# A change to a kernel

A Trainium2 kernel in raw Bass. Each change is traced through the code before it is run; then its result is given, and at the end why.

## The inputs

The reference program's inputs, by name, type and shape:

~~~text
x: float32 [6250, 256]
src: int32 [100000]
dst: int32 [100000]
L0_gnn_W_layer: float32 [256, 256]
L0_gnn_b_layer: float32 [256]
L0_gnn_w_a1: float32 [1, 256]
L0_gnn_b_a1: float32 [1]
L0_gnn_w_a2: float32 [1, 256]
L0_gnn_b_a2: float32 [1]
L0_mix_wq: float32 [256, 256]
L0_mix_bq: float32 [256]
L0_mix_wk: float32 [256, 256]
L0_mix_bk: float32 [256]
L0_mix_wv: float32 [256, 256]
L0_mix_bv: float32 [256]
L0_mix_wo: float32 [256, 256]
L0_mix_bo: float32 [256]
L0_ffn_W_fx: float32 [256, 512]
L0_ffn_b_fx: float32 [512]
L0_ffn_W_x: float32 [256, 512]
L0_ffn_b_x: float32 [512]
L0_ffn_W_slice: float32 [64, 64]
L0_ffn_b_slice: float32 [64]
L0_ffn_W_q: float32 [64, 64]
L0_ffn_W_k: float32 [64, 64]
L0_ffn_W_v: float32 [64, 64]
L0_ffn_W_out: float32 [512, 256]
L0_ffn_b_out: float32 [256]
L0_ffn_temperature: float32 [1, 8, 1, 1]
~~~

## The kernel

This version passes the check below. Parts that the changes do not touch are left out, as marked.

~~~python
from contextlib import ExitStack
import concourse.bass as bass
from concourse import mybir
F32 = mybir.dt.float32
I32 = mybir.dt.int32
BF16 = mybir.dt.bfloat16
U8 = mybir.dt.uint8
ALU = mybir.AluOpType
ACT = mybir.ActivationFunctionType
AX = mybir.AxisListType.X
N = 6250
D = 256
E = 100000
R = 125
T = N // R
DC = D // 128
EP = 125
EJ = E // EP
TW = D + 2
Q = 17
CH = Q * 128
ITEMS = T + E // CH + 1
U = 3
TAIL = T % U or U
ITEMS += (TAIL - ITEMS) % U
MIN_ROUNDS, MAX_ROUNDS = (T - TAIL) // U, (ITEMS - TAIL) // U
NOBODY = 200
CHUNKS = (0, 80, 240, 480, EJ)
CW = max(hi - lo for lo, hi in zip(CHUNKS, CHUNKS[1:]))
H = 5
TA = 26
SB = 40
HEADS = 8
HD = D // HEADS
FH = 8
G = 64
INNER = FH * G
IC = INNER // 128
EPS = 1e-5
LN_EPS = 1e-5
NORM_EPS = 1e-6
SLICE_SCALE = G ** -0.5
class Arena:
    def __init__(self, tensor, start, end):
        self.tensor, self.at, self.end = tensor, start, end
    def take(self, partitions, *shape, dtype=F32):
        n = 1
        for s in shape:
            n *= s
        words = n if dtype in (F32, I32) else (n + 1) // 2 if dtype == BF16 else (n + 3) // 4
        assert self.at + words <= self.end, (self.at, words, self.end)
        ap = self.tensor[0:partitions, self.at:self.at + words]
        self.at += words
        if dtype != F32:
            ap = ap.bitcast(dtype)
        if len(shape) == 2:
            ap = ap.rearrange("p (a b) -> p a b", a=shape[0])
        if len(shape) == 3:
            ap = ap.rearrange("p (a b c) -> p a b c", a=shape[0], b=shape[1])
        return ap
def bass_gps(nc, x, src, dst, gnn_W, gnn_b, gnn_wa1, gnn_ba1, gnn_wa2, gnn_ba2,
# ... lines 62 to 64 left out
    with ctx:
        def sem(name):
            return ctx.enter_context(nc.semaphore(name))
        def row(v):
            return v.rearrange("(a d) -> a d", a=1)
        bank = [ctx.enter_context(nc.psum_tensor(f"bank{i}", [128, 512], F32)) for i in range(8)]
        X = ctx.enter_context(nc.sbuf_tensor("X", [R, T, D], F32))
        BIG_W = T * INNER
        REST_W = 14400
        big = ctx.enter_context(nc.sbuf_tensor("big", [128, BIG_W], F32))
        rest = ctx.enter_context(nc.sbuf_tensor("rest", [128, REST_W], F32))
        table = nc.dram_tensor("node_table", [N, TW], F32, kind="Internal").ap()
        slots = nc.dram_tensor("edge_slots", [(ITEMS) * CH, 2], I32, kind="Internal").ap()
# ... lines 78 to 80 left out
        iota_r = keep.take(128, 128)
# ... lines 82 to 86 left out
        WT = keep.take(128, DC, D)
# ... lines 88 to 90 left out
        with ExitStack() as _:
# ... lines 92 to 143 left out
            QT = b.take(128, DC, N)
            wq, wk, wv, wo = (b.take(128, DC, D) for _ in range(4))
            W = b.take(128, DC, D)
# ... lines 147 to 156 left out
            M = b.take(128, DC, D)
            B = b.take(128, DC, 128)
# ... lines 159 to 169 left out
            with nc.Block() as block:
                @block.sync
                def _(sp):
# ... lines 173 to 179 left out
                    for lo, hi in ((0, 112), (112, R)):
                        sp.dma_start(X[lo:hi], xv[lo:hi]).then_inc(x_in, 16)
                    def chunked(w):
                        return w.rearrange("(c p) n -> p c n", p=128)
                    def column(v):
                        return v.rearrange("(c p) -> p c", p=128)
# ... lines 186 to 239 left out
                def _(pe):
# ... lines 241 to 278 left out
                    def turn(t, u):
                        pe.wait_ge(xn_done, t + 1)
                        for c in range(DC):
                            mm = pe.transpose(bank[0][:, c * R:(c + 1) * R], xn[:, u, c * 128:(c + 1) * 128],
                                              ident[0:R, 0:R])
                        mm.then_inc(xnT_psum, 1)
                    def project(t, u, ahead):
                        pe.wait_ge(xnT_done, t + 1)
                        pe.wait_ge(av_done, 2 * t)
# ... lines 288 to 341 left out
                    def norms(t, u):
                        for c in range(DC):
                            mm = pe.matmul(bank[3 * u][:, c * R:(c + 1) * R], B[:, c, :], QT[:, c, bass.ds(t * R, R)],
                                           start=True, stop=True)
                        mm.then_inc(norm_psum, 1)
                    def mix(t):
                        pe.wait_ge(mixed, t)
                        pe.wait_ge(qn_done, t + 1)
                        for c in range(DC):
                            pe.matmul(bank[1][0:R, 0:D], qn[:, c, :], M[:, c, :], start=c == 0, stop=False)
                        pe.matmul(bank[1][0:R, 0:D], ones[0:1, 0:R], bo, start=False, stop=True).then_inc(mix_psum, 1)
                    norms(0, 0)
                    with pe.Fori(0, T // 2 - 1) as k:
# ... lines 355 to 368 left out
                def _(act):
# ... lines 370 to 378 left out
                    for c, (lo, hi) in enumerate(zip(CHUNKS[:-1], CHUNKS[1:-1])):
                        with act.Fori(0, T // H) as k:
                            for h in range(H):
                                t = H * k + h
                                act.wait_ge(scanned_s, c * T + t + 1)
                                act.copy(first[:, bass.ds(t, 1)], scanned[:, h, hi - lo - 1:hi - lo]).then_inc(carried, 1)
                    act.wait_ge(stats_done, 1)
                    act.activation(rstd, var, ACT.Sqrt).then_inc(std_done, 1)
                    def turned(t, u):
                        act.wait_ge(xnT_psum, t + 1)
                        act.copy(xnT[:, u].rearrange("p c r -> p (c r)"), bank[0][:, 0:DC * R]).then_inc(xnT_done, 1)
                    def k_and_q(t, u, ahead):
                        if ahead:
                            act.wait_ge(q_psum, t)
# ... lines 393 to 409 left out
                def _(dve):
                    n = [0]
                    def step(ins):
                        n[0] += 1
                        ins.then_inc(rk, 1)
                        dve.wait_ge(rk, n[0])
# ... lines 416 to 425 left out
                    dve.memset(signs[:, 0:1], float(EJ)).then_inc(to_count, 1)
                    dve.tensor_scalar(below, iota_r[0:EP, 0:TA], -1.0, -0.5, ALU.mult, ALU.add).then_inc(to_count, 1)
                    with dve.Fori(0, (T - TA) // 2) as k:
                        for half in range(2):
# ... lines 430 to 448 left out
                    for c, (lo, hi) in enumerate(zip(CHUNKS, CHUNKS[1:])):
                        w = hi - lo
                        tiles = tile_f[:, lo:hi]
                        if c:
                            dve.wait_ge(carried, c * T)
                        with dve.Fori(0, T // H) as k:
                            g = c * T + H * k
                            dve.wait_ge(picked, g)
                            for h in range(H):
                                dve.tensor_scalar(masks[:, h, 0:w], tiles, iota_r[0:EP, bass.ds(H * k + h, 1)], None,
                                                  ALU.is_equal).then_inc(masked, 1)
                            if hi < EJ:
                                dve.wait_ge(carried, g)
                            for h in range(H):
                                dve.wait_ge(masked, g + (h + 1))
                                dve.tensor_tensor_scan(scanned[:, h, 0:w], one_row[:, 0:w], masks[:, h, 0:w],
                                                       first[:, bass.ds(H * k + h, 1)], ALU.mult,
                                                       ALU.add).then_inc(scanned_s, 1)
                            for h in range(H):
# ... lines 468 to 471 left out
                        dve.wait_ge(chunk_psum, c + 1)
                        dve.tensor_copy(place[:, lo:hi], bank[4 + c % 2][0:EP, 0:w]
                                        ).then_inc(place_ready, w // (2 * SB))
                    step(dve.tensor_tensor(cmp, begun.unsqueeze(1).to_broadcast([EP, ITEMS, T]),
                                           iota2[0:EP].unsqueeze(2).to_broadcast([EP, ITEMS, T]), ALU.is_le))
                    step(dve.tensor_reduce(item_row, cmp, AX, ALU.add))
                    dve.memset(is_same[:, 0:1], 0.0).then_inc(flags, 1)
                    dve.memset(is_last[:, 0:1], 0.0).then_inc(flags, 1)
                    dve.memset(item_tile[:, 0:1], 0).then_inc(flags, 1)
                    dve.tensor_tensor(is_same[:, 1:ITEMS], item_row[:, 1:ITEMS], item_row[:, 0:ITEMS - 1],
                                      ALU.is_equal).then_inc(flags, 1)
                    dve.tensor_tensor(is_last[:, 1:ITEMS], item_row[:, 0:ITEMS - 1], item_row[:, 1:ITEMS],
                                      ALU.is_lt).then_inc(flags, 1)
# ... lines 485 to 518 left out
                    def normalise(t, u):
                        dve.tensor_scalar(xn[:, u, 0:D], X[:, t, :], rstd[:, bass.ds(t, 1)], shift[:, bass.ds(t, 1)],
                                          ALU.mult, ALU.add).then_inc(xn_done, 1)
# ... lines 522 to 540 left out
                    with dve.Fori(0, T // 2 - 1) as k:
                        for u in range(2):
                            t = 2 * k + u
                            dve.wait_ge(table_out[1 - u], 16 * k + (16 if u else 0))
                            dve.wait_ge(kx_psum, t)
                            normalise(t + 1, 1 - u)
# ... lines 547 to 568 left out
                    def inverses(t, u):
                        dve.wait_ge(norm_psum, t + 1)
                        dve.wait_ge(qn_done, t)
                        dve.tensor_scalar(qr.rearrange("p c r -> p (c r)"), bank[3 * u][:, 0:DC * R], NORM_EPS, None,
                                          ALU.add).then_inc(norm_eps, 1)
                        dve.wait_ge(norm_eps, t + 1)
                        dve.reciprocal(qr, qr).then_inc(norm_inv, 1)
                    def divide(t):
                        dve.wait_ge(norm_inv, t + 1)
                        dve.tensor_tensor(qn, QT[:, :, bass.ds(t * R, R)], qr, ALU.mult).then_inc(qn_done, 1)
                    def add(t):
                        dve.wait_ge(mix_psum, t + 1)
                        dve.tensor_tensor(X[:, t, :], X[:, t, :], bank[1][0:R, 0:D], ALU.add).then_inc(mixed, 1)
# ... lines 582 to 600 left out
        WL = a.take(128, DC, INNER)
        bL = a.take(R, INNER)
        after_stats = a.at
        with ExitStack() as _:
            b = Arena(big, 0, BIG_W)
            Gt = b.take(128, U, Q * TW)
            V = b.take(128, U, Q, R)
            own_T = b.take(R, Q * 128, dtype=BF16)
            item = a.take(128, U, Q * 2, dtype=I32)
            score, local = a.take(128, U, Q), a.take(128, U, Q)
            most = a.take(128, R)
            WxT, Wx = a.take(G, FH, D), a.take(128, DC, INNER)
            Wsl, bx, bsl, temp = a.take(G, G), a.take(G, FH), a.take(128, G), a.take(128, FH)
            fw_in, fw_psum, fw_done = sem("fw_in"), sem("fw_psum"), sem("fw_done")
            old, new, zn, zo, mo, fade, keepf = (a.take(R, 1) for _ in range(7))
            base = a.take(R, T)
            cm = a.take(R, 2)
            left = a.take(R, 2)
            parts = a.take(R, 3, 2, dtype=BF16)
            ident16 = a.take(128, 128, dtype=BF16)
            cm_e = a.take(128, Q, 2)
            z, weight = a.take(128, Q), a.take(128, Q)
            AGG = a.take(R, D + 1)
            An, AnT, flagT = a.take(R, D + 1), a.take(128, DC, R), a.take(1, R)
            sinv = a.take(R, 1)
            GROUPS = [range(g, min(g + 4, Q)) for g in range(0, Q, 4)]
            NG = len(GROUPS)
            PARTS = [range(8), range(8, Q)]
            assert NG == 5
            bT, bMost, bCM, bAgg, bAnT, bOut = (0, 1, 2), 3, 4, 5, 7, 6
            item_in, half_gathered, rest_gathered, half_used, used = ([sem(f"{n}{u}") for u in range(U)] for n in (
                "item_in", "half_gathered", "rest_gathered", "half_used", "used"))
            (s_set, s_score, s_v, s_most, s_mostT, s_small, s_fade, s_turned, s_cm, s_cme, s_z, s_exp, s_w, s_agg, s_an,
             s_anT, s_anTc, s_out, s_x, s_stat, s_fin) = (sem(n) for n in (
                 "set_up", "scored", "v_built", "most_done", "most_turned", "small_step", "fade_done", "own_turned",
                 "cm_psum", "cm_copied", "z_step", "exp_done", "w_built", "agg_step", "an_step", "anT_psum", "anT_copied",
                 "out_psum", "x_added", "stat_done", "final_step"))
            v_turned, marked, s_temp = sem("v_turned"), sem("marked"), sem("temp_step")
            mark = a.take(1, 1)
            SM, SZ, SA = 13, 4, 3
            with nc.Block() as block:
                @block.sync
                def _(sp):
                    with nc.allow_non_contiguous_dma(reason="columns of small vectors"):
                        sp.dma_start(Wx, W_x.rearrange("(c p) n -> p c n", p=128)).then_inc(fw_in, 16)
                        sp.dma_start(Wsl, W_slice).then_inc(fw_in, 16)
                        sp.dma_start(bx, b_x.rearrange("(h j) -> j h", h=FH)).then_inc(fw_in, 16)
                        sp.dma_start(bsl, row(b_slice).to_broadcast([128, G])).then_inc(fw_in, 16)
                        sp.dma_start(temp, temperature.rearrange("a h b c -> (a b c) h").to_broadcast([128, FH])
                                     ).then_inc(fw_in, 16)
                    more = sp.value_load(rounds, min_val=MIN_ROUNDS, max_val=MAX_ROUNDS)
                    view = slots.rearrange("(c p q) w -> c p (q w)", p=128, q=Q)
                    def load(i, u):
                        sp.wait_ge(s_score, 3 * i)
                        sp.dma_start(item[:, u, :], view[bass.ds(i, 1)].rearrange("c p f -> (c p) f")
                                     ).then_inc(item_in[u], 16)
                    with sp.Fori(0, more) as k:
                        for u in range(U):
                            load(U * k + u, u)
                    for u in range(TAIL):
                        load(U * more + u, u)
                @block.gpsimd
                def _(pool):
                    more = pool.value_load(rounds, min_val=MIN_ROUNDS, max_val=MAX_ROUNDS)
                    def gather(k, u):
                        for part, (freed, gathered) in enumerate(((half_used, half_gathered), (used, rest_gathered))):
                            pool.wait_ge(freed[u], k + 1)
                            pool.wait_ge(marked, 2 * (U * k + u) + part)
                            pool.tensor_tensor(mark, iota_r[0:1, 0:1], iota_r[0:1, 0:1], ALU.add).then_inc(marked, 1)
                            if part == 0:
                                pool.wait_ge(item_in[u], 16)
                                pool.sem_clear(item_in[u])
                            for q in PARTS[part]:
                                pool.indirect_dma_start(
                                    Gt[:, u, q * TW:(q + 1) * TW], None, table,
# ... lines 676 to 683 left out
                def _(pe):
# ... lines 685 to 697 left out
                    for h in range(FH):
                        mm = pe.matmul(bank[6][:, h * G:(h + 1) * G], bx[:, h:h + 1].to_broadcast([G, 128]), Wsl,
                                       start=True, stop=True)
                    mm.then_inc(fw_psum, 1)
                    pe.wait_ge(fw_done, 8)
                    bank16 = [bank[i][0:R, 0:256].bitcast(BF16) for i in bT]
                    def upper(ap):
                        return ap.bitcast(BF16).rearrange("p (r w) -> p r w", w=2)[:, :, 1]
                    pe.wait_ge(s_set, 4)
                    def turn(i, u):
                        free = [NG * i + NG - 1, NG * i + NG, NG * i + NG, NG * i + NG + 1, NG * i + NG + 2]
                        for g, qs in enumerate(GROUPS):
                            pe.wait_ge(s_turned, free[g])
                            pe.wait_ge(s_v, Q * i + (qs[-1] + 1))
                            for j, q in enumerate(qs):
                                mm = pe.transpose(bank16[g % 3][:, j * 128:(j + 1) * 128], upper(V[:, u, q, :]), ident16)
                            mm.then_inc(v_turned, 1)
                    def turn_largest(i):
                        pe.wait_ge(s_most, i + 1)
                        pe.transpose(bank[bMost][0:R, 0:128], most, ident).then_inc(s_mostT, 1)
                    def spread(i):
                        pe.wait_ge(s_turned, NG * i + 2 * NG)
                        pe.wait_ge(s_small, SM * i + SM)
                        pe.wait_ge(s_cme, i)
                        for q in range(Q):
                            mm = pe.matmul(bank[bCM][:, 6 * q:6 * q + 6], own_T[:, q * 128:(q + 1) * 128],
                                           parts.rearrange("p s w -> p (s w)"), start=True, stop=True)
                        mm.then_inc(s_cm, 1)
                    def into_x(i):
                        pe.wait_ge(s_an, SA * i + SA)
                        pe.wait_ge(s_anTc, 2 * i)
                        for c in range(DC):
                            pe.transpose(bank[bAnT][:, c * R:(c + 1) * R], An[:, c * 128:(c + 1) * 128], ident[0:R, 0:R])
                        pe.transpose(bank[bAnT][0:1, 256:256 + R], An[:, D:D + 1], ident[0:R, 0:R]).then_inc(s_anT, 1)
                    def out_x(i):
                        pe.wait_ge(s_anTc, 2 * i + 2)
                        pe.wait_ge(s_x, i)
                        for c in range(DC):
                            pe.matmul(bank[bOut][0:R, 0:D], AnT[:, c, :], WT[:, c, :], start=c == 0, stop=False)
                        pe.matmul(bank[bOut][0:R, 0:D], flagT, gb_row, start=False, stop=True).then_inc(s_out, 1)
                    def sum_edges(i, u, groups):
                        for qs in groups:
                            pe.wait_ge(s_w, Q * (i + 1) + (qs[-1] + 1))
                            for q in qs:
                                mm = pe.matmul(bank[bAgg][0:R, 0:D + 1], V[:, u, q, :],
                                               Gt[:, u, q * TW:q * TW + D + 1], start=q == 0, stop=q == Q - 1)
                            if qs[-1] == PARTS[0][-1]:
                                mm.then_inc(half_used[u], 1)
                            if qs[-1] == Q - 1:
                                mm.then_inc(used[u], 1)
                    def step(i, u, ahead):
                        spread(i)
                        if ahead:
                            turn(i + 1, (u + 1) % U)
                        into_x(i)
                        out_x(i)
                        if ahead:
                            turn_largest(i + 1)
                        sum_edges(i, u, GROUPS)
# ... lines 757 to 767 left out
                def _(act):
                    more = act.value_load(rounds, min_val=MIN_ROUNDS, max_val=MAX_ROUNDS)
                    def turned(i):
                        act.wait_ge(s_cm, i)
                        for g, qs in enumerate(GROUPS):
                            w = 128 * len(qs)
                            act.wait_ge(v_turned, NG * i + (g + 1))
                            act.activation(own_T[:, g * 512:g * 512 + w], bank[bT[g % 3]][0:R, 0:256].bitcast(BF16)[:, 0:w],
                                           ACT.Sign).then_inc(s_turned, 1)
                    def turn_sums(i):
                        act.wait_ge(s_anT, i + 1)
                        act.wait_ge(s_out, i)
                        act.copy(AnT.rearrange("p c r -> p (c r)"), bank[bAnT][:, 0:DC * R]).then_inc(s_anTc, 1)
                        act.copy(flagT, bank[bAnT][0:1, 256:256 + R]).then_inc(s_anTc, 1)
                    def step(i, u, ahead):
                        act.wait_ge(s_small, SM * i + SM)
                        act.activation(fade, mo, ACT.Exp).then_inc(s_fade, 1)
                        if ahead:
                            turned(i + 1)
                        turn_sums(i)
                        act.wait_ge(s_z, SZ * i + SZ)
                        act.activation(weight, z, ACT.Exp).then_inc(s_exp, 1)
                    turned(0)
                    with act.Fori(0, more) as k:
# ... lines 792 to 797 left out
                def _(dve):
# ... lines 799 to 805 left out
                    dve.memset(Gt[:, U - 1], 0.0).then_inc(s_set, 1)
                    dve.memset(z, 0.0).then_inc(s_w, Q)
                    dve.memset(cm_e, 0.0).then_inc(s_set, 1)
                    dve.memset(AGG, 0.0).then_inc(s_fin, 1)
# ... lines 810 to 822 left out
                    dve.wait_ge(fw_psum, 2)
                    def heads(p):
                        return temp[0:p].unsqueeze(2).to_broadcast([p, FH, G])
                    def split(ap):
                        return ap.rearrange("p (h g) -> p h g", h=FH)
                    for c in range(DC):
                        dve.tensor_tensor(split(WL[:, c, :]), split(bank[4 + c][:, :]), heads(128), ALU.mult).then_inc(fw_done, 1)
                    dve.tensor_tensor(split(bL), split(bank[6][0:R, :]), bsl[0:R].unsqueeze(1).to_broadcast([R, FH, G]),
                                      ALU.add).then_inc(fw_done, 1)
                    dve.wait_ge(fw_done, 7)
                    dve.tensor_tensor(split(bL), split(bL), heads(R), ALU.mult).then_inc(fw_done, 1)
                    dve.wait_ge(fw_done, 8)
                    def add_sums(i, done, count):
                        dve.wait_ge(done, count)
                        dve.scalar_tensor_tensor(AGG, AGG, keepf, bank[bAgg][0:R, 0:D + 1], ALU.mult,
                                                 ALU.add).then_inc(s_an, 1)
                        dve.wait_ge(s_an, SA * i + 1)
                        dve.tensor_scalar(sinv, AGG[:, D:D + 1], 1e-30, None, ALU.max).then_inc(s_agg, 1)
                        dve.wait_ge(s_agg, i + 1)
                        dve.reciprocal(sinv, sinv).then_inc(s_an, 1)
                        dve.wait_ge(s_an, SA * i + 2)
                        dve.wait_ge(s_anT, i)
                        dve.tensor_scalar(An, AGG, sinv, None, ALU.mult).then_inc(s_an, 1)
                    def add_x(i):
                        tile = dve.value_load(item_tile[0:1, bass.ds(i, 1)], min_val=0, max_val=T - 1)
                        dve.wait_ge(s_out, i + 1)
                        dve.scalar_tensor_tensor(X[:, tile, :], bank[bOut][0:R, 0:D], is_last[:, bass.ds(i, 1)],
                                                 X[:, tile, :], ALU.mult, ALU.add).then_inc(s_x, 1)
                        dve.wait_ge(s_x, i + 1)
                        dve.bn_stats(stats2[:, tile, :], X[:, tile, :]).then_inc(s_stat, 1)
                    def build(i, u, k):
                        rows = Gt[:, u, :].rearrange("p (q w) -> p q w", q=Q)
                        for part, gathered in enumerate((half_gathered, rest_gathered)):
                            lo, hi = PARTS[part][0], PARTS[part][-1] + 1
                            dve.wait_ge(gathered[u], 16 * (hi - lo) * (k + 1))
                            dve.tensor_scalar(score[:, u, lo:hi], rows[:, lo:hi, D + 1], a2min, None,
                                              ALU.subtract).then_inc(s_score, 1)
                            if part == 0:
                                dve.tensor_copy(local[:, u, :], item[:, u, :].rearrange("p (q w) -> p q w", w=2)[:, :, 1]
                                                ).then_inc(s_score, 1)
                            dve.wait_ge(s_score, 3 * (i + U - 1) + 2 + part)
                            for q in PARTS[part]:
                                dve.tensor_scalar(V[:, u, q, :], iota_r[:, 0:R], local[:, u, q:q + 1],
                                                  score[:, u, q:q + 1], ALU.is_equal, ALU.mult).then_inc(s_v, 1)
                    def largest(i, u):
                        dve.wait_ge(s_v, Q * i + Q)
                        dve.wait_ge(s_mostT, i)
                        dve.tensor_reduce(most, V[:, u].rearrange("p q r -> p r q"), AX, ALU.max).then_inc(s_most, 1)
                    def maxima(i):
                        def small(j, ins):
                            ins.then_inc(s_small, 1)
                            dve.wait_ge(s_small, SM * i + j)
                        tile = dve.value_load(item_tile[0:1, bass.ds(i + 1, 1)], min_val=0, max_val=T - 1)
                        own = base[:, bass.ds(tile, 1)]
                        dve.wait_ge(s_fade, i)
                        dve.wait_ge(s_cm, i)
                        small(1, dve.tensor_tensor(old, new, is_same[:, bass.ds(i, 1)], ALU.mult))
                        dve.wait_ge(s_mostT, i + 1)
                        small(2, dve.tensor_reduce(new, bank[bMost][0:R, 0:128], AX, ALU.max))
                        small(3, dve.tensor_tensor(new, new, old, ALU.max))
                        dve.tensor_tensor(zo, own, old, ALU.add).then_inc(s_small, 1)
                        small(5, dve.tensor_tensor(zn, own, new, ALU.add))
                        dve.tensor_scalar(cm[:, 0:1], own, 0.0, None, ALU.add).then_inc(s_small, 1)
                        dve.scalar_tensor_tensor(mo, zo, 0.01, zo, ALU.mult, ALU.max).then_inc(s_small, 1)
                        small(8, dve.scalar_tensor_tensor(cm[:, 1:2], zn, 0.01, zn, ALU.mult, ALU.max))
                        dve.tensor_tensor(mo, mo, cm[:, 1:2], ALU.subtract).then_inc(s_small, 1)
                        small(10, dve.tensor_copy(parts[:, 0, :], cm))
                        small(11, dve.tensor_tensor(left, cm, parts[:, 0, :], ALU.subtract))
                        small(12, dve.tensor_copy(parts[:, 1, :], left))
                        dve.tensor_tensor(parts[:, 2, :], left, parts[:, 1, :], ALU.subtract).then_inc(s_small, 1)
                    def exponents(i, u):
                        dve.wait_ge(s_cm, i + 1)
                        dve.tensor_reduce(cm_e, bank[bCM][:, 0:6 * Q].rearrange("p (q s w) -> p q w s", q=Q, s=3), AX,
                                          ALU.add).then_inc(s_cme, 1)
                        dve.wait_ge(s_cme, i + 1)
                        dve.tensor_tensor(z, cm_e[:, :, 0], score[:, u, :], ALU.add).then_inc(s_z, 1)
                        dve.wait_ge(s_z, SZ * i + 1)
                        dve.scalar_tensor_tensor(z, z, 0.01, z, ALU.mult, ALU.max).then_inc(s_z, 1)
                        dve.wait_ge(s_z, SZ * i + 2)
                        dve.tensor_tensor(z, z, cm_e[:, :, 1], ALU.subtract).then_inc(s_z, 1)
                        dve.wait_ge(s_z, SZ * i + 3)
                        dve.tensor_scalar(z, z, 0.0, None, ALU.min).then_inc(s_z, 1)
                    def weigh(i, u):
                        dve.wait_ge(s_exp, i + 1)
                        for q in range(Q):
                            dve.tensor_scalar(V[:, u, q, :], iota_r[:, 0:R], local[:, u, q:q + 1], weight[:, q:q + 1],
                                              ALU.is_equal, ALU.mult).then_inc(s_w, 1)
                    def step(i, u, k, ahead):
                        maxima(i)
                        if ahead:
                            build(i + 1, (u + 1) % U, k + 1 if u == U - 1 else k)
                        add_sums(i, used[(u - 1) % U], k + 1 if u == 0 else k + 2)
                        exponents(i, u)
                        if ahead:
                            largest(i + 1, (u + 1) % U)
                        dve.wait_ge(s_fade, i + 1)
                        dve.tensor_tensor(keepf, fade, is_same[:, bass.ds(i, 1)], ALU.mult).then_inc(s_fin, 1)
                        weigh(i, u)
                        add_x(i)
                    build(0, 0, 0)
                    largest(0, 0)
                    with dve.Fori(0, more) as k:
                        for u in range(U):
                            step(U * k + u, u, k, True)
                    for u in range(TAIL):
                        step(U * more + u, u, more, u < TAIL - 1)
                    add_sums(U * more + TAIL, used[TAIL - 1], more + 2)
                    add_x(U * more + TAIL)
        a = Arena(rest, after_stats, REST_W)
        M2 = a.take(128, IC, D)
        mean, rstd, shift = a.take(R, T), a.take(R, T), a.take(R, T)
        after_m2 = a.at
        FB, FU = 4, 8
        SW = big[0:R, 0:T * INNER].rearrange("p (t n) -> p t n", t=T)
        with ExitStack() as _:
            var = a.take(R, T)
            y, yT = a.take(R, FU, D + 1), a.take(128, 2, DC, R)
            L = a.take(R, FB, INNER)
            top, tot, inv = a.take(R, 2, FH), a.take(R, 2, FH), a.take(R, 2, FH)
            zero_row = a.take(1, 512)
            fs = sem("fs")
            sq_in, sq_done = sem("sq_in"), sem("sq_done")
            y_done, yT_psum, yT_done, l_psum, l_done = (sem(n) for n in ("y_done", "yT_psum", "yT_done", "l_psum", "l_done"))
            l_top, l_sub, l_exp, l_tot, l_inv, sw_done, sum_psum = (sem(n) for n in (
                "l_top", "l_sub", "l_exp", "l_tot", "l_inv", "sw_done", "sum_psum"))
            zeros, sw_kept = sem("zeros"), sem("sw_kept")
            with nc.Block() as block:
                @block.tensor
                def _(pe):
                    pe.wait_ge(zeros, 3)
                    for c in range(IC):
                        pe.matmul(bank[4 + c][:, 0:D + 1], zero_row[:, 0:128], zero_row[:, 0:D + 1], start=True,
                                  stop=False, skip_group_check=True)
                    def turn(t, u):
                        pe.wait_ge(y_done, t + 1)
                        for c in range(DC):
                            mm = pe.transpose(bank[3 * (u % 2)][:, c * R:(c + 1) * R], y[:, u, c * 128:(c + 1) * 128],
                                              ident[0:R, 0:R])
                        mm.then_inc(yT_psum, 1)
                    def logits(t, u):
                        pe.wait_ge(yT_done, t + 1)
                        for c in range(DC):
                            mm = pe.matmul(bank[1 + u % 2][0:R, :], yT[:, u % 2, c, :], WL[:, c, :], start=c == 0,
                                           stop=c == DC - 1)
                        mm.then_inc(l_psum, 1)
                    def sums(t, u):
                        pe.wait_ge(sw_done, t + 2)
                        for c in range(IC):
                            mm = pe.matmul(bank[4 + c][:, 0:D + 1], L[:, u % FB, c * 128:(c + 1) * 128], y[:, u, :],
                                           start=False, stop=False, skip_group_check=True)
                        mm.then_inc(sum_psum, 1)
                    def step(t, u, ahead):
                        if ahead:
                            pe.wait_ge(yT_done, t + 1)
                            turn(t + 2, (u + 2) % FU)
                        sums(t - 1, (u - 1) % FU)
                        if ahead:
                            pe.wait_ge(l_done, t + 1)
                            logits(t + 2, (u + 2) % FU)
# ... lines 982 to 987 left out
                    for t in range(T - 2, T):
                        step(t, t % FU, False)
                    sums(T - 1, (T - 1) % FU)
                    for c in range(IC):
                        mm = pe.matmul(bank[4 + c][:, 0:D + 1], zero_row[:, 0:128], zero_row[:, 0:D + 1], start=False,
                                       stop=True, skip_group_check=True)
                    mm.then_inc(sum_psum, 1)
# ... lines 995 to 999 left out
                    def turned(t, u):
                        act.wait_ge(yT_psum, t + 1)
                        act.copy(yT[:, u % 2].rearrange("p c r -> p (c r)"), bank[3 * (u % 2)][:, 0:DC * R]
                                 ).then_inc(yT_done, 1)
                    def exp(t, u):
                        act.wait_ge(l_sub, t + 1)
                        act.activation(L[:, u], L[:, u], ACT.Exp).then_inc(l_exp, 1)
# ... lines 1007 to 1017 left out
                def _(pool):
                    pool.memset(zero_row, 0.0).then_inc(zeros, 1)
                    pool.memset(L[:, FB - 1], 0.0).then_inc(zeros, 1)
                    pool.memset(y[:, FU - 1], 0.0).then_inc(zeros, 1)
                    def keep_sw(t, u):
                        pool.wait_ge(sw_done, t + 2)
                        pool.tensor_copy(SW[:, t, :], L[:, u]).then_inc(sw_kept, 1)
                    with pool.Fori(0, T // FB) as k:
                        for u in range(FB):
                            keep_sw(FB * k + u, u)
                    for t in range(T - T % FB, T):
                        keep_sw(t, t % FB)
                @block.vector
                def _(dve):
                    n = [0]
                    def step(ins):
                        n[0] += 1
                        ins.then_inc(fs, 1)
                        dve.wait_ge(fs, n[0])
# ... lines 1037 to 1053 left out
                    def split(ap):
                        return ap.rearrange("p (h g) -> p h g", h=FH)
                    dve.memset(inv, 0.0).then_inc(sw_done, 1)
                    dve.memset(tot, 0.0).then_inc(sw_kept, 2)
                    dve.wait_ge(sw_done, 1)
                    dve.wait_ge(sw_kept, 2)
                    def normalise(t, u):
                        dve.tensor_scalar(y[:, u, 0:D], X[:, t, :], rstd[:, bass.ds(t, 1)], shift[:, bass.ds(t, 1)],
                                          ALU.mult, ALU.add).then_inc(y_done, 1)
                    def biased(t, u):
                        dve.wait_ge(l_psum, t + 1)
                        dve.tensor_tensor(L[:, u], bank[1 + u % 2][0:R, :], bL, ALU.add).then_inc(l_done, 1)
                    def maxima(t, u):
                        dve.wait_ge(l_done, t + 1)
                        dve.tensor_reduce(top[:, u % 2], split(L[:, u]), AX, ALU.max).then_inc(l_top, 1)
                    def below(t, u):
                        dve.wait_ge(l_top, t + 1)
                        dve.tensor_tensor(split(L[:, u]), split(L[:, u]),
                                          top[:, u % 2].unsqueeze(2).to_broadcast([R, FH, G]),
                                          ALU.subtract).then_inc(l_sub, 1)
                    def totals(t, u):
                        dve.wait_ge(l_exp, t + 1)
                        dve.tensor_reduce(tot[:, u % 2], split(L[:, u]), AX, ALU.add).then_inc(l_tot, 1)
                    def inverse(t, u):
                        dve.wait_ge(l_tot, t + 1)
                        dve.reciprocal(inv[:, u % 2], tot[:, u % 2]).then_inc(l_inv, 1)
                    def divide(t, u):
                        dve.wait_ge(l_inv, t + 1)
                        dve.tensor_tensor(split(L[:, u]), split(L[:, u]),
                                          inv[:, u % 2].unsqueeze(2).to_broadcast([R, FH, G]),
                                          ALU.mult).then_inc(sw_done, 1)
                    for t in range(3):
# ... lines 1086 to 1088 left out
                    below(0, 0)
                    def soften(t, i, ahead=True, further=True):
                        u, v = i % FB, (i + 1) % FB
                        if ahead:
                            dve.wait_ge(sum_psum, t)
                            dve.wait_ge(sw_kept, t)
# ... lines 1095 to 1097 left out
                        totals(t, u)
                        if ahead:
                            maxima(t + 1, v)
                        inverse(t, u)
                        if ahead:
                            below(t + 1, v)
                        divide(t, u)
# ... lines 1105 to 1110 left out
        with ExitStack() as _:
# ... lines 1112 to 1120 left out
            P, PT = a.take(G, INNER), sT
# ... lines 1122 to 1127 left out
                def _(sp):
                    for to, of in ((Wfx, W_fx.rearrange("(c p) n -> p c n", p=128)), (bfx, row(b_fx)), (Wq, W_q), (Wk, W_k),
                                   (Wv, W_v), (Wo, W_out.rearrange("(h c) d -> c h d", h=FH))):
                        sp.dma_start(to, of).then_inc(aw_in, 16)
                def head(h, of=None):
                    return slice(h * G, (h + 1) * G)
# ... lines 1134 to 1173 left out
                def _(act):
                    act.wait_ge(ad, 12)
                    act.activation(P, P, ACT.Exp, scale=SLICE_SCALE).then_inc(ae, 1)
# ... lines 1177 to 1179 left out
                    def step(ins):
                        n[0] += 1
                        ins.then_inc(ad, 1)
                        dve.wait_ge(ad, n[0])
                    def split(ap_):
                        return ap_.rearrange("p (h g) -> p h g", h=FH)
# ... lines 1186 to 1222 left out
        with ExitStack() as _:
# ... lines 1224 to 1231 left out
            with nc.Block() as block:
                @block.sync
                def _(sp):
                    sp.dma_start(bout, row(b_out).to_broadcast([R, D])).then_inc(bo_in, 16)
                    with sp.Fori(0, T // 2) as k:
                        for u in range(2):
                            t = 2 * k + u
                            sp.wait_ge(o_done, t + 1)
                            sp.dma_start(out[bass.ds(t * R, R), :], res[:, u]).then_inc(o_out[u], 16)
                    for u in range(2):
                        sp.wait_ge(o_out[u], 16 * (T // 2))
                @block.gpsimd
                def _(pool):
                    for t in range(2):
                        pool.tensor_copy(sw_in[:, t], SW[:, t, :]).then_inc(sw_here, 1)
                    with pool.Fori(0, T // 2 - 1) as k:
                        for u in range(2):
                            t = 2 * k + u
                            pool.wait_ge(swT_psum, t + 1)
                            pool.tensor_copy(sw_in[:, u], SW[:, t + 2, :]).then_inc(sw_here, 1)
                @block.tensor
                def _(pe):
                    def turn(t, u):
                        pe.wait_ge(sw_here, t + 1)
                        for c in range(IC):
                            mm = pe.transpose(bank[u][:, c * R:(c + 1) * R], sw_in[:, u, c * 128:(c + 1) * 128],
                                              ident[0:R, 0:R])
                        mm.then_inc(swT_psum, 1)
                    def out_of(t, u):
                        pe.wait_ge(swT_done, t + 1)
                        for c in range(IC):
                            mm = pe.matmul(bank[2 + u][0:R, 0:D], swT[:, u, c, :], M2[:, c, :], start=c == 0,
                                           stop=c == IC - 1)
                        mm.then_inc(o_psum, 1)
                    turn(0, 0)
                    with pe.Fori(0, (T - 2) // FU) as k:
                        for i in range(FU):
                            t, u = FU * k + i, i % 2
                            pe.wait_ge(swT_done, t)
                            turn(t + 1, 1 - u)
                            pe.wait_ge(o_sum, FU * k + (i - 1) if i else FU * k)
                            out_of(t, u)
                    pe.wait_ge(swT_done, T - 2)
# ... lines 1275 to 1279 left out
                def _(act):
                    def turned(t, u):
                        act.wait_ge(swT_psum, t + 1)
                        act.copy(swT[:, u].rearrange("p c r -> p (c r)"), bank[u][:, 0:IC * R]).then_inc(swT_done, 1)
                    for t in range(2):
                        turned(t, t)
                    with act.Fori(0, T // 2 - 1) as k:
                        for u in range(2):
                            t = 2 * k + u
                            act.wait_ge(o_psum, t + 1)
                            turned(t + 2, u)
                @block.vector
                def _(dve):
                    dve.wait_ge(bo_in, 16)
                    with dve.Fori(0, T // 2) as k:
                        for u in range(2):
                            t = 2 * k + u
                            dve.wait_ge(o_out[u], 16 * k)
                            dve.wait_ge(o_psum, t + 1)
                            dve.tensor_tensor(res[:, u], X[:, t, :], bank[2 + u][0:R, 0:D], ALU.add).then_inc(o_sum, 1)
                            dve.wait_ge(o_sum, t + 1)
                            dve.tensor_tensor(res[:, u], res[:, u], bout, ALU.add).then_inc(o_done, 1)
_INS = ["x", "src", "dst", "L0_gnn_W_layer", "L0_gnn_b_layer", "L0_gnn_w_a1", "L0_gnn_b_a1", "L0_gnn_w_a2",
# ... lines 1303 to 1305 left out
def kernel(**inputs):
# ... lines 1307 to 1312 left out
    for name in _INS:
        a = _np.ascontiguousarray(inputs[name])
        arrays[f"in_{name}_dram"] = a
        args.append(nc.dram_tensor(f"in_{name}_dram", a.shape, _mybir.dt.from_np(a.dtype), kind="ExternalInput").ap())
    result = nc.dram_tensor("out_dram", (N, D), F32, kind="ExternalOutput").ap()
# ... lines 1318 to 1321 left out
~~~

## The check

Each version is built for the chip and then run in the instruction-level simulator with its race detector on. The run must end, and the outputs must be finite and agree with the reference within bounds. A version can fail by a data race, a semaphore race, a deadlock, NaN or inf, wrong values, a read of memory that it has not written, or a refusal by the build. The simulator fills memory that was never written with NaN and refuses most reads of bytes that still belong to an earlier tile.

## Change 1, to the kernel above

~~~diff
--- before.py
+++ after.py
@@ -636,6 +636,7 @@
                  "cm_psum", "cm_copied", "z_step", "exp_done", "w_built", "agg_step", "an_step", "anT_psum", "anT_copied",
                  "out_psum", "x_added", "stat_done", "final_step"))
             v_turned, marked, s_temp = sem("v_turned"), sem("marked"), sem("temp_step")
+            s_eq = sem("own_rows_marked")
             mark = a.take(1, 1)
             SM, SZ, SA = 13, 4, 3
             with nc.Block() as block:
@@ -850,7 +851,11 @@
                                                  X[:, tile, :], ALU.mult, ALU.add).then_inc(s_x, 1)
                         dve.wait_ge(s_x, i + 1)
                         dve.bn_stats(stats2[:, tile, :], X[:, tile, :]).then_inc(s_stat, 1)
-                    def build(i, u, k):
+                    def own_rows(u, lo, hi):
+                        return dve.tensor_tensor(V[:, u, lo:hi, :], iota_r[:, 0:R].unsqueeze(1).to_broadcast([128, hi - lo, R]),
+                                                 local[:, u, lo:hi].unsqueeze(2).to_broadcast([128, hi - lo, R]),
+                                                 ALU.is_equal)
+                    def build(i, u, k, first=False):
                         rows = Gt[:, u, :].rearrange("p (q w) -> p q w", q=Q)
                         for part, gathered in enumerate((half_gathered, rest_gathered)):
                             lo, hi = PARTS[part][0], PARTS[part][-1] + 1
@@ -861,9 +866,11 @@
                                 dve.tensor_copy(local[:, u, :], item[:, u, :].rearrange("p (q w) -> p q w", w=2)[:, :, 1]
                                                 ).then_inc(s_score, 1)
                             dve.wait_ge(s_score, 3 * (i + U - 1) + 2 + part)
-                            for q in PARTS[part]:
-                                dve.tensor_scalar(V[:, u, q, :], iota_r[:, 0:R], local[:, u, q:q + 1],
-                                                  score[:, u, q:q + 1], ALU.is_equal, ALU.mult).then_inc(s_v, 1)
+                            own_rows(u, lo, hi).then_inc(s_eq, 1)
+                            dve.wait_ge(s_eq, part + 1 if first else 3 * i + part)
+                            dve.tensor_tensor(V[:, u, lo:hi, :], V[:, u, lo:hi, :],
+                                              score[:, u, lo:hi].unsqueeze(2).to_broadcast([128, hi - lo, R]),
+                                              ALU.mult).then_inc(s_v, hi - lo)
                     def largest(i, u):
                         dve.wait_ge(s_v, Q * i + Q)
                         dve.wait_ge(s_mostT, i)
@@ -902,11 +909,15 @@
                         dve.tensor_tensor(z, z, cm_e[:, :, 1], ALU.subtract).then_inc(s_z, 1)
                         dve.wait_ge(s_z, SZ * i + 3)
                         dve.tensor_scalar(z, z, 0.0, None, ALU.min).then_inc(s_z, 1)
-                    def weigh(i, u):
+                    def weigh(i, u, ahead):
+                        own_rows(u, 0, Q).then_inc(s_eq, 1)
                         dve.wait_ge(s_exp, i + 1)
-                        for q in range(Q):
-                            dve.tensor_scalar(V[:, u, q, :], iota_r[:, 0:R], local[:, u, q:q + 1], weight[:, q:q + 1],
-                                              ALU.is_equal, ALU.mult).then_inc(s_w, 1)
+                        dve.wait_ge(s_eq, 3 * i + (5 if ahead else 3))
+                        for part in PARTS:
+                            lo, hi = part[0], part[-1] + 1
+                            dve.tensor_tensor(V[:, u, lo:hi, :], V[:, u, lo:hi, :],
+                                              weight[:, lo:hi].unsqueeze(2).to_broadcast([128, hi - lo, R]),
+                                              ALU.mult).then_inc(s_w, hi - lo)
                     def step(i, u, k, ahead):
                         maxima(i)
                         if ahead:
@@ -917,9 +928,9 @@
                             largest(i + 1, (u + 1) % U)
                         dve.wait_ge(s_fade, i + 1)
                         dve.tensor_tensor(keepf, fade, is_same[:, bass.ds(i, 1)], ALU.mult).then_inc(s_fin, 1)
-                        weigh(i, u)
+                        weigh(i, u, ahead)
                         add_x(i)
-                    build(0, 0, 0)
+                    build(0, 0, 0, first=True)
                     largest(0, 0)
                     with dve.Fori(0, more) as k:
                         for u in range(U):
~~~

### Trace

1. The hunks in order.
 - Hunk 1 adds the semaphore `s_eq`, named `own_rows_marked`.
 - Hunk 2 adds `own_rows(u, lo, hi)`, a `tensor_tensor` that writes 0/1 into `V[:, u, lo:hi, :]` from `iota_r` and `local`, and gives `build` a flag `first`.
 - Hunk 3 replaces the 8 or 9 per-q `tensor_scalar` calls in `build` by mask, wait on `s_eq`, and multiply by `score`, with `s_v` raised by `hi - lo`.
 - Hunk 4 does the same in `weigh`: one mask over all Q placed before the `s_exp` wait, then two multiplies by `weight` with `s_w` raised by 8 and 9.
 - Hunk 5 passes `ahead` to `weigh` and `first=True` to the first `build`.

2. Shapes. `V = b.take(128, U, Q, R)`, so `V[:, u, lo:hi, :]` is [128, n, 125] with n = 8, 9 or 17. `iota_r[:, 0:R].unsqueeze(1)` broadcasts to [128, n, 125]. `local[:, u, lo:hi]` is [128, n], and after `unsqueeze(2)` it broadcasts to [128, n, 125]. `score` has the same form, and `weight` is [128, Q]. Each operand has a partition dim and two free dims. All are fp32 in SBUF and use all 128 partitions, so the two SBUF inputs start in the same quadrant. That matches the condition in the Trainium skill, page "VectorE: DVE Perf Modes", under which the two-input hang cannot arise. The printed `cmp` instruction uses the same kinds of broadcast, and `is_equal` already serves in `tensor_tensor` for `is_same`. The operands are legal.

3. In-place multiply. Output and first input are the same access pattern, and `tensor_tensor` has no 2-port mode that would split the stream. Each element is read before its own position is written. Nothing is shifted, so overlap is harmless.

4. Does the multiply see a finished mask? A same-engine read after write on VectorE needs a semaphore, so `s_eq` must be exact. The increments run as follows.
 - `build(0, first=True)`: part 0 gives 1 and waits `part + 1` = 1. Part 1 gives 2 and waits 2.
 - Step 0, ahead: `build(1)` part 0 gives 3 and waits 3*1+0 = 3. Part 1 gives 4 and waits 4. `weigh(0)` gives 5 and waits 0+5 = 5.
 - Step 1: `build(2)` gives 6 and 7, waits 6 and 7. `weigh(1)` gives 8 and waits 3+5 = 8.
 
 In general, step i ahead begins at 3i+2, its build reaches 3i+3 and 3i+4 (waits 3(i+1)+part), and weigh reaches 3i+5.

5. Middle and tail trips. With T = 50 and U = 3, `TAIL` = 2. For `more` = 16 the loop covers i = 0..47. Step 47 ends at 146. Tail u = 0 is i = 48 with ahead true: its build gives 147 and 148, waits 3*49 = 147 and 148, and weigh gives 149, waits 144+5 = 149. Tail u = 1 is i = 49 with ahead false: weigh gives 150 and waits 147+3 = 150. No wait is too low (stale) or too high (hang). All increments come from VectorE, one instruction each, so no foreign increment can meet them.

6. Bulk increments of `s_v`. PE waits for Q*i + 4, 8, 12, 16, 17 by group. The counter now goes to Q*i+8 after q 0..7 and Q*i+17 after q 8..16. Groups 0 and 1 need q up to 7 and are released at +8. Groups 2 to 4 can only be released at +17. `largest` waits Q*i + Q, the full value. The mask carries no `s_v` increment, so PE cannot transpose a bare mask. Increments above 1 on an engine instruction already occur in `dve.memset(z, 0.0).then_inc(s_w, Q)`.

7. Bulk increments of `s_w`. The memset supplies Q. `weigh(i)` then reaches Q*(i+1)+8 and Q*(i+1)+17. `sum_edges` waits Q*(i+1)+4, 8, 12, 16, 17, with the same mapping. `half_used` follows group 1, which ends at q = 7 and is released after the first multiply, so the gather of the next half is still fed. Delivery is later, but no wait lacks its source.

8. Is the early mask in `weigh` racing with readers of `V[:, u]`? It now runs before `dve.wait_ge(s_exp, i + 1)`, which looks dangerous. The earlier readers are PE's `turn(i, u)` and VectorE's own `largest(i, u)`. Before `weigh(i)`, `exponents(i, u)` executes `dve.wait_ge(s_cm, i + 1)`. That value comes from the last matmul of `spread(i)`, and in the printed PE `step` the transposes of `turn(i, u)` were issued in step i-1, ahead of `spread(i)`. The tensor engine page says matmuls start and complete in program order, and transposes are matmuls, so those reads are over. For i = 0 the priming calls on PE lie in the left-out lines; `spread(0)` needs `s_turned` from `turn(0, 0)`'s results, which gives the same order. `largest(i)` is covered too: `maxima(i)` waited `s_mostT` at i+1, which follows `s_most`.

9. Can the early mask meet `sum_edges`? PE in step i-1 may still be reading `V[:, (u-1)%3]`, and step i's `sum_edges` waits for `s_w` above Q*(i+1), which only the multiplies supply. The slot differs in the first case and is guarded in the second. `turn(i+1)` reads slot u+1, which also differs.

10. Can `build(i+1)` overwrite V while `sum_edges(i-2)` reads that slot? Part 0's mask covers q 0..7 only and follows `half_gathered`, whose gathers waited for `half_used[u]`. Part 1's mask covers 8..16 and follows `rest_gathered`, gated by `used[u]`. The mask keeps to `lo:hi`, so the two halves keep their separate guards. A mask over all Q at part 0 is not done here.

11. Inputs of the masks. `local[:, u, :]` is written in part 0 and awaited through `s_score` at 3*(i+U-1)+2 before `own_rows`. Part 1 waits one more, which covers its score slice. In `weigh(i)`, `local` of slot u is not rewritten until `build(i+3)`. `weight` is read only after the `s_exp` wait, which precedes both multiplies. ACT's next write of `weight` waits on `s_z` of i+1, issued by VectorE behind these multiplies in its FIFO and after the completion waits of `add_x`: `s_out` there needs `AGG`-side steps, and `exponents(i+1)` follows `add_sums(i+1, ...)`, which waits `used` of item i, a sum that needed all of `s_w`. The ordering is firm.

12. Values. Formerly (iota == local) * score; now 1.0 or 0.0 stored in fp32 and then multiplied by the same number. The products are bit-identical, so the sign trick on the upper bf16 halves is unchanged. Never-written V bytes are not read, since the mask only writes V.

13. Resources. No SBUF is added. One semaphore joins a set whose full count is partly left out. The name repeats none that is printed.

14. Weighing. No fault was found. The riskiest new access is the mask in `weigh` ahead of `s_exp`, and `dve.wait_ge(s_cm, i + 1)` in `exponents` closes it. What remains uncertain is unseen priming lines and the semaphore total. The forecast is that the version passes.

Verdict before the run: it passes the check (chance of passing: 91 in 100).

### Result

The version passed the check. It also gave the right result on a Trainium2 chip.

## Why change 1 passed

A near version deadlocked:

~~~text
DeadlockException: Deadlock detected!
simulate(): machine quiescent with 14 timeline(s) still parked — deadlock:
  Core 0: DVE waits for an instruction of its own.
  The program has branches, so an instruction said to be still to come may never run.
  Core 0: DVE is stuck at I-3467 (EventSemaphore, just before kernel.py:871): own_rows_marked (Sem196) is 3 and must be >= 4. DVE I-3462 (TensorTensor, kernel.py:855) adds 1 on each pass of its loop, and DVE is stuck in that loop at I-3467; 12 more instructions would add to it.
[cut]
~~~

From that version to this one:

~~~diff
--- before.py
+++ after.py
@@ -856,5 +856,5 @@
                                                  local[:, u, lo:hi].unsqueeze(2).to_broadcast([128, hi - lo, R]),
                                                  ALU.is_equal)
-                    def build(i, u, k):
+                    def build(i, u, k, first=False):
                         rows = Gt[:, u, :].rearrange("p (q w) -> p q w", q=Q)
                         for part, gathered in enumerate((half_gathered, rest_gathered)):
@@ -868,5 +868,5 @@
                             dve.wait_ge(s_score, 3 * (i + U - 1) + 2 + part)
                             own_rows(u, lo, hi).then_inc(s_eq, 1)
-                            dve.wait_ge(s_eq, 3 * i + part + 1)
+                            dve.wait_ge(s_eq, part + 1 if first else 3 * i + part)
                             dve.tensor_tensor(V[:, u, lo:hi, :], V[:, u, lo:hi, :],
                                               score[:, u, lo:hi].unsqueeze(2).to_broadcast([128, hi - lo, R]),
@@ -913,5 +913,5 @@
                         own_rows(u, 0, Q).then_inc(s_eq, 1)
                         dve.wait_ge(s_exp, i + 1)
-                        dve.wait_ge(s_eq, 3 * i + (6 if ahead else 3))
+                        dve.wait_ge(s_eq, 3 * i + (5 if ahead else 3))
                         for part in PARTS:
                             lo, hi = part[0], part[-1] + 1
@@ -931,5 +931,5 @@
                         weigh(i, u, ahead)
                         add_x(i)
-                    build(0, 0, 0)
+                    build(0, 0, 0, first=True)
                     largest(0, 0)
                     with dve.Fori(0, more) as k:
~~~

The easiest place to break is the `s_eq` count. It must let each multiply start only after its own mask, because the Trainium skill's "VectorE: DVE Perf Modes" says a same-engine read after write is not made safe by the DRAIN. By the code, `build(0)` raises it to 1 and 2, and step 0 then runs `build(1)` before `weigh(0)`. The masks therefore bring it to 3, 4 and 5. `dve.wait_ge(s_eq, part + 1 if first else 3 * i + part)` asks for 1, 2, 3, 4, and `3 * i + (5 if ahead else 3)` asks for 5: each wait equals the count its own mask produces.

The near version asked for `3 * i + part + 1`. That fits `build(0)`, but at `build(1)`, part 0, it asks for 4 while only three masks have been issued. The message says exactly this: `own_rows_marked` "is 3 and must be >= 4". The next increment stands behind the stuck wait on VectorE, so it never comes. Its `weigh` would have asked for 3i+6 where the count is 3i+5 (not run).

The rule, from the code and the message: a wait may not ask for more than the increments ahead of it on its only producing queue. The early mask in `weigh` is kept safe by `dve.wait_ge(s_cm, i + 1)` in `exponents` and by the `s_mostT` wait in `maxima`.

The trace in hindsight. Step 4 decided it, with step 5 for the tail. Recounted, 3, 4, 5 in step 0 and 147 to 150 in the tail agree with the code.

Step 9 is false: PE "may still be reading `V[:, (u-1)%3]`". Before `weigh(i)`, `add_sums` has waited on `used[(u - 1) % U]`, so the sum of item i-1 is complete. The conclusion stands.

Step 13's semaphore doubt is settled for the build by the pass; the near message prints the new one as Sem196. The priming calls in step 8 rested on left-out lines; the run showed no fault there. Both the simulator and the chip runs gave right results.

To carry over. When one per-iteration semaphore counts instructions from both a run-ahead stage and the current stage, and the engine that waits on it is its only producer, write out its value in issue order for the prologue, the first trip and the tail, and compare each wait with the count at its own producer: one too high hangs where no further increment stands ahead of the wait, one too low lets a same-engine read go stale.
